# A change to a kernel

A Trainium2 kernel in Tile for eight cores. Each change is traced through the code before it is run; then its result is given, and at the end why.

## The inputs

From the reference program:

~~~python
kernel_name = 'mk_adj_resnorm_d4_adj_r2_2b5698'
~~~

The reference program's inputs, by name, type and shape, before any split over the cores:

~~~text
x: bfloat16 [2048, 64]
adj: bfloat16 [2048, 2048]
L0_gnn_theta: bfloat16 [2]
L0_gnn_W: bfloat16 [64, 64]
L0_gnn_b: bfloat16 [64]
L1_gnn_t: bfloat16 [1]
L2_gnn_W: bfloat16 [128, 64]
L2_gnn_b: bfloat16 [64]
L3_gnn_weight: bfloat16 [64, 64]
~~~

## The kernel

This version passes the check below.

~~~python
from concourse import mybir
import concourse.bass as bass
F32 = mybir.dt.float32
BF = mybir.dt.bfloat16
F16 = mybir.dt.float16
U32 = mybir.dt.uint32
AF = mybir.ActivationFunctionType
ALU = mybir.AluOpType
ET = mybir.EngineType
X = mybir.AxisListType.X
EPS = 1e-5
HALVES = ((0, 64), (64, 128))
def input_shard_spec():
    return {}
def group_slots(eng, pid):
    g = pid // 2
    h1, h0 = g // 2, g % 2
    return [eng.snap(e) for e in (g, h1 * 2 + (1 - h0), (1 - h1) * 2 + h0, (1 - h1) * 2 + (1 - h0))]
def kernel(tc, ins, outs):
    nc = tc.nc
    with tc.sbuf_pool(name="sb", bufs=1) as sb, tc.psum_pool(name="pm", bufs=1) as pm, tc.psum_pool(
        name="px", bufs=2
    ) as px, tc.manual_schedule(engines={ET.PE, ET.DVE, ET.Activation, ET.Pool, ET.SP}):
        _body(tc, nc, ins, outs, sb, pm, px)
def _body(tc, nc, ins, outs, sb, pm, px):
    adj, x, out = ins["adj"], ins["x"], outs[0]
    V, S, G, T = nc.vector, nc.scalar, nc.gpsimd, nc.tensor
    cdr = nc.dram_tensor("cdr", [2, 2048], F32)
    tbl = nc.dram_tensor("tbl", [2048, 256], F16)
    def tl(shape, dt, name):
        return sb.tile(shape, dt, name=name)
    pv = nc.vector.partition_id()
    vg = group_slots(nc.vector, pv)
    vr = [nc.vector.snap(e * 2) for e in vg]
    vown = [nc.vector.snap(pv % 2 * 2 + t) for t in range(2)]
    vsib = [nc.vector.snap(2 - pv % 2 * 2 + t) for t in range(2)]
    wr = tl([64, 3, 64], BF, "wr")
    w0 = tl([64, 64], BF, "w0")
    xo = tl([128, 2, 64], BF, "xo")
    th = tl([128, 2], BF, "th")
    S.dma_start(out=th[:], in_=ins["L0_gnn_theta"][:].unsqueeze(0).broadcast_to([128, 2]))
    S.dma_start(out=wr[:, 2, :], in_=ins["L3_gnn_weight"][:, :])
    ones = tl([128, 128], F32, "ones")
    G.memset(ones[:], 1.0)
    idf = tl([128, 128], F32, "idf")
    G.affine_select(out=idf[:], in_=ones[:], compare_op=ALU.is_equal, fill=0.0, base=0, pattern=[[-1, 128]], channel_multiplier=1)
    G.dma_start(out=wr[:, 0:2, :], in_=ins["L2_gnn_W"][:, :].rearrange("(h k) f -> k h f", k=64))
    G.dma_start(out=w0[:], in_=ins["L0_gnn_W"][:, :])
    gz = tl([128, 8], U32, "gz")
    for i in range(8):
        G.memset(gz[:, i : i + 1], 256 * i)
    e1 = tl([128, 1], F32, "e1")
    G.memset(e1[:], EPS)
    E = tl([128, 2, 128, 4], F16, "E")
    G.memset(E[:], 0.0)
    bb0 = tl([128, 64], BF, "bb0")
    bb2 = tl([128, 64], BF, "bb2")
    zb = tl([128, 512], BF, "zb")
    V.memset(zb[:], 0.0)
    idb = tl([128, 128], BF, "idb")
    V.tensor_copy(idb[:], idf[:])
    idh = tl([128, 128], F16, "idh")
    V.tensor_copy(idh[:], idf[:])
    xg = tl([128, 4], U32, "xg")
    for i in range(4):
        V.tensor_copy(xg[:, i : i + 1], gz[:, bass.ds(vr[i], 1)])
    cen = tl([64, 64], F16, "cen")
    V.tensor_scalar(cen[:], idf[0:64, 0:64], -1.0 / 64, None, op0=ALU.add)
    wcat = tl([64, 256], F16, "wcat")
    V.tensor_copy(wcat[:, 0:64], idf[0:64, 0:64])
    ps = nc.sync.partition_id()
    sg = group_slots(nc.sync, ps)
    sown = nc.sync.snap(ps % 2 * 2)
    ssib = nc.sync.snap(2 - ps % 2 * 2)
    adv = adj[:, :].rearrange("(a q) c -> a q c", q=4)
    Ao = [tl([128, 2, 512], BF, f"Ao{c}") for c in range(4)]
    As = [tl([128, 2, 512], BF, f"As{c}") for c in range(4)]
    Ag = [tl([128, 12, 512], BF, f"Ag{c}") for c in range(4)]
    def load(dst, g, q, n, c):
        nc.sync.dma_start(out=dst, in_=adv[bass.ds(sg[g] * 128, 128), q if n == 4 else bass.ds(q, n), bass.ds(sg[c] * 512, 512)])
    def load_rows(c, g, q, n):
        k = 4 * (g - 1) + q
        load(Ag[c][:, k : k + n, :], g, slice(0, 4) if n == 4 else q, n, c)
    def gate(dst):
        G.memset(dst, 0.0)
    for c in range(4):
        load(Ao[c][:], 0, sown, 2, c)
    nc.sync.dma_start(out=xo[:], in_=x[:, :].rearrange("(a q) f -> a q f", q=4)[bass.ds(sg[0] * 128, 128), bass.ds(sown, 2), :])
    load(As[0][:], 0, ssib, 2, 0)
    for q in range(3):
        load_rows(0, 1, q, 1)
    dall = tl([128, 8, 2], F32, "dall")
    vall = tl([128, 8, 2], F32, "vall")
    call = tl([128, 8, 2], F32, "call")
    Yall = [tl([128, 8, 64], F16, f"Yall{t}") for t in range(2)]
    Y3all = [tl([128, 8, 64], F16, f"Y3all{t}") for t in range(2)]
    oall = tl([128, 8, 2, 64], BF, "oall")
    shared = [dall[:], vall[:], call[:], tbl[:, :], Yall[0][:], Yall[1][:], Y3all[0][:], Y3all[1][:], oall[:]]
    with tc.collective(replica_groups=[list(range(8))], shared_outs=shared, sems=10) as cc:
        def bcast(i, dst, src, pat):
            cc.remote_dma_broadcast_einops(dst[:], src[:], remote_sem=cc.sems[i], repeat=pat)
            cc.wait_inc(cc.sems[i], 16, acquire=[dst[:]])
        tg = tl([128, 2], F32, "tg")
        S.activation(tg[:], th[:], AF.Sigmoid)
        t0i = tl([128, 1, 128], F32, "t0i")
        S.activation(t0i[:, 0, :], idf[:], AF.Copy, scale=tg[:, 0:1])
        warm = tl([128, 1], F32, "warm")
        S.activation(warm[:], e1[:], AF.Abs_reciprocal_sqrt)
        def fill(n, nm):
            pf = pm.tile([128, 512], F32, name=nm)
            for _ in range(n):
                T.matmul(pf[:], lhsT=zb[:, 0:128], rhs=zb[:], start=True, stop=True, skip_group_check=True)
        AT = [tl([128, 4, 256], BF, f"AT{g}") for g in range(4)]
        rs = tl([128, 2, 4], F32, "rs")
        junks = [tl([128, 512], BF, f"junk{i}") for i in range(4)]
        wc = tl([64, 256], F16, "wc")
        w0c = tl([64, 256], F16, "w0c")
        w3t = tl([64, 64], F16, "w3t")
        xT = tl([64, 2, 128], BF, "xT")
        tm = tl([128, 2, 256], F16, "tm")
        fill(4, "pm00")
        pz = pm.tile([64, 64], BF, name="pm10")
        T.transpose(pz[:], wr[:, 2, :], idb[0:64, 0:64])
        fill(1, "pm00")
        V.tensor_copy(wcat[:, 64:128], wr[:, 1, :])
        V.tensor_copy(wcat[:, 128:192], wr[:, 0, :])
        V.tensor_copy(w3t[:], pz[:])
        p1 = pm.tile([64, 64], F32, name="pm01")
        T.matmul(p1[:], lhsT=w3t[:], rhs=cen[:], start=True, stop=True)
        dmine = tl([128, 2], F32, "dmine")
        for g in range(4):
            pool, nm = (px, "px") if g < 2 else (pm, f"pm2{g % 2}")
            pt = pool.tile([128, 4, 2, 128], BF, name=nm)
            for q in range(4):
                for it in range(2):
                    T.transpose(pt[:, q, it, :], Ao[g][:, it, q::4], idb[:])
            for t in range(2):
                V.tensor_scalar(junks[2 * (g % 2) + t][:], Ao[g][:, t, :], 1.0, None, op0=ALU.mult, op1=ALU.add, accum_out=rs[:, t, g : g + 1])
            if g == 0:
                V.tensor_copy(wcat[:, 192:256], p1[:])
            if g == 3:
                V.tensor_reduce(dmine[:], rs[:], axis=X, op=ALU.add)
                bcast(0, dall, dmine, "R p f -> S p R f")
                gate(Ag[0][:, 3, 0:1])
                load_rows(0, 1, 3, 1)
                for gg in (2, 3):
                    for q2 in range(4):
                        load_rows(0, gg, q2, 1)
                load(As[1][:], 0, ssib, 2, 1)
                load_rows(1, 1, 0, 2)
            S.copy(AT[g][:], pt[:].rearrange("p a b c -> p a (b c)"))
            if g == 1:
                p1 = pm.tile([64, 256], F32, name="pm11")
                T.matmul(p1[:], lhsT=cen[:], rhs=wcat[:], start=True, stop=True)
                S.copy(wc[:], p1[:])
        Bo = tl([128, 2, 256], F16, "Bo")
        B = tl([128, 14, 256], F16, "B")
        rdo = tl([128, 2], F32, "rdo")
        V.reciprocal(rdo[:], dmine[:])
        rto = tl([128, 2], F32, "rto")
        for t in range(2):
            u = 1 - t
            V.tensor_scalar(Bo[:, t : t + 1, 128 * u : 128 * u + 128], AT[0][:, bass.ds(vown[t], 1), 128 * u : 128 * u + 128], rdo[:, t : t + 1], tg[:, 1:2], op0=ALU.mult, op1=ALU.mult)
        p3 = px.tile([64, 2, 128], BF, name="px")
        for t in range(2):
            T.transpose(p3[:, t, :], xo[:, t, :], idb[:])
        fill(3, "pm00")
        P = [[None, None] for _ in range(4)]
        for c in range(3):
            for t in range(2):
                P[c][t] = pm.tile([128, 512], F32, name=f"pm{c}{t}")
        def rows(c, kt, c0=0, c1=512):
            return As[c][:, kt, c0:c1] if kt < 2 else Ag[c][:, kt - 2, c0:c1]
        def own(c, ts=((0, 1), (1, 0), (0, 0), (1, 1))):
            for kt, t in ts:
                T.matmul(P[c][t][:], lhsT=Bo[:, kt, 128 * t : 128 * t + 128], rhs=Ao[c][:, kt, :], start=kt != t, stop=False, skip_group_check=True)
        def chunk(c, ts, k0, k1=14):
            for kt in range(k0, k1):
                for t in ts:
                    T.matmul(P[c][t][:], lhsT=B[:, kt, 128 * t : 128 * t + 128], rhs=rows(c, kt), start=False, stop=kt == 13, skip_group_check=True)
        for c in range(3):
            own(c, ((0, 1), (1, 0)))
        p2 = px.tile([64, 256], F32, name="px")
        T.matmul(p2[:], lhsT=w0[:], rhs=wc[:], start=True, stop=True)
        ri = tl([128, 16], F32, "ri")
        drel = tl([128, 16], F32, "drel")
        for i in range(4):
            V.tensor_copy(drel[:, 4 * i : 4 * i + 4], dall[:, bass.ds(vr[i], 2), :].rearrange("p s t -> p (s t)"))
        V.reciprocal(ri[:], drel[:])
        dinv = tl([128, 16], F32, "dinv")
        S.activation(dinv[:], drel[:], AF.Abs_reciprocal_sqrt)
        rdt = tl([128, 16], F32, "rdt")
        V.tensor_scalar(rdt[:], ri[:], tg[:, 1:2], None, op0=ALU.mult)
        def mkb_act(k0, k1):
            for kt in range(k0, k1):
                S.activation(B[:, kt, :], AT[(kt + 2) // 4][:, (kt + 2) % 4, :], AF.Copy, scale=rdt[:, kt + 2 : kt + 3])
        def mkb(k0, k1):
            for kt in range(k0, k1):
                V.tensor_scalar(B[:, kt, :], AT[(kt + 2) // 4][:, (kt + 2) % 4, :], rdt[:, kt + 2 : kt + 3], None, op0=ALU.mult)
        def rel(src, name):
            r = tl([128, 16], F32, name)
            for i in range(4):
                V.tensor_copy(r[:, 4 * i : 4 * i + 4], src[:, bass.ds(vr[i], 2), :].rearrange("p s t -> p (s t)"))
            return r
        def hilo(src, name):
            hl = tl([128, 2, 16], BF, name)
            V.tensor_copy(hl[:, 0, :], src)
            V.tensor_tensor(hl[:, 1, :], src, hl[:, 0, :], op=ALU.subtract)
            return hl
        def matvec(hl, name):
            p = px.tile([128, 2, 2], F32, name="px")
            for kt in range(16):
                for t in range(2):
                    T.matmul(p[:, t, :], lhsT=AT[kt // 4][:, kt % 4, 128 * t : 128 * t + 128], rhs=hl[:, :, kt], start=(kt == 0 and t == 0), stop=(kt == 15), skip_group_check=True)
            r = tl([128, 2], F32, name)
            V.tensor_reduce(r[:], p[:], axis=X, op=ALU.add)
            return r
        V.tensor_scalar(rto[:], rdo[:], tg[:, 1:2], None, op0=ALU.mult)
        dhl = hilo(dinv[:], "dhl")
        for t in range(2):
            V.scalar_tensor_tensor(Bo[:, t : t + 1, 128 * t : 128 * t + 128], AT[0][:, bass.ds(vown[t], 1), 128 * t : 128 * t + 128], rto[:, t : t + 1], t0i[:], op0=ALU.mult, op1=ALU.add)
        rsb = tl([128, 2], F32, "rsb")
        V.tensor_copy(rsb[:], rdt[:, bass.ds(vsib[0], 2)])
        for t in range(2):
            V.tensor_scalar(B[:, t : t + 1, :], AT[0][:, bass.ds(vsib[t], 1), :], rsb[:, t : t + 1], None, op0=ALU.mult)
        q1 = matvec(dhl, "q1")
        mkb(2, 4)
        vm = tl([128, 2], F32, "vm")
        V.tensor_tensor(vm[:], q1[:], rdo[:], op=ALU.mult)
        bcast(1, vall, vm, "R p f -> S p R f")
        gate(Ag[1][:, 2, 0:1])
        G.dma_start(out=bb0[:], in_=ins["L0_gnn_b"][:].unsqueeze(0).broadcast_to([128, 64]))
        G.dma_start(out=bb2[:], in_=ins["L2_gnn_b"][:].unsqueeze(0).broadcast_to([128, 64]))
        for gg, q in ((1, 2), (2, 0), (2, 2)):
            load_rows(1, gg, q, 2)
        for c in range(3):
            own(c, ((0, 0), (1, 1)))
        mkb_act(10, 14)
        S.copy(xT[:], p3[:])
        S.copy(w0c[:], p2[:])
        mkb(4, 10)
        dg = tl([128, 2, 128], F16, "dg")
        for t in range(2):
            V.tensor_copy(E[:, t, :, bass.ds(vown[t], 1)], idb[:].unsqueeze(2))
        for t in range(2):
            S.activation(dg[:, t, :], idf[:], AF.Copy, scale=dmine[:, t : t + 1])
        chunk(0, (0, 1), 0, 3)
        dio = tl([128, 2], F32, "dio")
        S.activation(dio[:], dmine[:], AF.Abs_reciprocal_sqrt)
        z1 = tl([128, 2], F32, "z1")
        V.tensor_scalar(z1[:], q1[:], tg[:, 0:1], None, op0=ALU.mult)
        vhl = hilo(rel(vall, "vrel")[:], "vhl")
        q2 = matvec(vhl, "q2")
        z2 = tl([128, 2], F32, "z2")
        V.scalar_tensor_tensor(z2[:], q2[:], tg[:, 1:2], z1[:], op0=ALU.mult, op1=ALU.add)
        z3 = tl([128, 2], F32, "z3")
        V.tensor_tensor(z3[:], z2[:], dio[:], op=ALU.mult)
        z4 = tl([128, 2], F32, "z4")
        V.scalar_tensor_tensor(z4[:], z3[:], 1.0, dmine[:], op0=ALU.add, op1=ALU.mult)
        ic = tl([128, 2], F32, "ic")
        cm = tl([128, 2], F32, "cm")
        S.activation(cm[:], z4[:], AF.Abs_reciprocal_sqrt)
        bcast(2, call, cm, "R p f -> S p R f")
        gate(Ag[1][:, 8, 0:1])
        for q in (0, 2):
            load_rows(1, 3, q, 2)
        nc.sync.dma_start(out=cdr[0, :].rearrange("(r p t) -> p r t", p=128, t=2), in_=call[:])
        nc.sync.dma_start(out=cdr[1, :].rearrange("(g p q) -> p g q", p=128, q=4), in_=call[:].rearrange("p (g s) t -> p g (s t)", s=2))
        cb = [tl([128, 512], F32, f"cb{c}") for c in range(4)]
        load(As[2][:], 0, ssib, 2, 2)
        for gg in range(1, 3):
            load_rows(2, gg, 0, 4)
        for c in range(4):
            h = c // 3
            nc.sync.dma_start(out=cb[c][:], in_=cdr[h : h + 1, bass.ds(sg[c] * 512, 512)].broadcast_to([128, 512]))
        load_rows(2, 3, 0, 4)
        load(As[3][:], 0, ssib, 2, 3)
        for gg in range(1, 4):
            load_rows(3, gg, 0, 4)
        V.reciprocal(ic[:], cm[:])
        chunk(0, (0, 1), 3)
        for t in range(2):
            T.matmul(P[0][t][:], lhsT=dg[:, t, :], rhs=E[:, t, :, :].rearrange("p a b -> p (a b)"), start=False, stop=True, skip_group_check=True)
        p4 = px.tile([128, 2, 256], F32, name="px")
        for t in range(2):
            T.matmul(p4[:, t, :], lhsT=xT[:, t, :], rhs=w0c[:], start=True, stop=True)
        S.copy(tm[:], p4[:])
        tall = tbl[:, :].rearrange("(r p t) f -> p r t f", p=128, t=2)
        inc = cc.remote_dma_broadcast_einops(tall, tm[:], remote_sem=cc.sems[3], repeat="R p t f -> S p R t f")
        cc.wait_inc(cc.sems[3], inc, acquire=[tall])
        th3 = tl([128, 4, 256], F16, "th3")
        nc.sync.dma_start(out=th3[:].rearrange("p (s t) f -> p s (t f)", s=2), in_=tbl[:, :].rearrange("(r p t) f -> p r (t f)", p=128, t=2)[:, bass.ds(sg[3] * 2, 2), :])
        ATa = tl([128, 8, 2, 256], BF, "ATa")
        for i in range(4):
            V.tensor_copy(ATa[:, bass.ds(vr[i], 2), :, :], AT[i][:].rearrange("p (s t) i -> p s t i", s=2))
        xb = tl([128, 2, 64], F32, "xb")
        V.tensor_tensor(xb[:], xo[:], bb0[:].unsqueeze(1).broadcast_to([128, 2, 64]), op=ALU.add)
        xi0 = tl([128, 2, 64], F16, "xi0")
        for t in range(2):
            V.tensor_scalar(xi0[:, t, :], xb[:, t, :], ic[:, t : t + 1], None, op0=ALU.mult)
        chunk(1, (0, 1), 0)
        p5 = px.tile([64, 2, 128], F16, name="px")
        for t in range(2):
            T.transpose(p5[:, t, :], xi0[:, t, :], idh[:])
        xiT = tl([64, 2, 128], F16, "xiT")
        S.copy(xiT[:], p5[:])
        eb = tl([128, 2], F32, "eb")
        V.tensor_scalar(eb[:], z4[:], EPS * EPS / 0.81, None, op0=ALU.mult)
        dgr = tl([128, 2], F32, "dgr")
        V.tensor_scalar(dgr[:], dmine[:], 1.0, 1.0, op0=ALU.add, op1=ALU.max)
        fl = tl([128, 2], F32, "fl")
        V.tensor_tensor(fl[:], dgr[:], dgr[:], op=ALU.mult)
        V.tensor_scalar(fl[:], fl[:], 1e-24, None, op0=ALU.mult)
        W = [tl([128, 2048], F32, f"W{t}") for t in range(2)]
        cv = [tl([128, 24], F32, f"cv{t}") for t in range(2)]
        ev = [tl([128, 24], F32, f"ev{t}") for t in range(2)]
        Gt = [tl([128, 4, 256], F16, f"G{t}") for t in range(2)]
        v8 = [tl([128, 8], F32, f"v8{t}") for t in range(2)]
        xi = [tl([128, 8], U32, f"xi{t}") for t in range(2)]
        xr = [tl([128, 8], U32, f"xr{t}") for t in range(2)]
        def scaled(c, t):
            V.tensor_tensor(
                W[t][:, 512 * c : 512 * c + 512].rearrange("p (s k t) -> p s k t", s=2, t=2),
                P[c][t][:].rearrange("p (k s t) -> p s k t", s=2, t=2),
                cb[c][:].rearrange("p (s k t) -> p s k t", s=2, t=2),
                op=ALU.mult,
            )
        def topk(c, t):
            V.max(cv[t][:, 8 * c : 8 * c + 8], W[t][:, 512 * c : 512 * c + 512])
        def early(t):
            V.max(v8[t][:], cv[t][:])
            V.max_index(xr[t][:], v8[t][:], W[t][:, 0:1536])
            V.tensor_tensor(xi[t][:, 0:4], xr[t][:, 0:4], xg[:, 0:1].broadcast_to([128, 4]), op=ALU.bitwise_xor)
            V.tensor_copy(ev[t][:, 0:4], v8[t][:, 0:4])
            for m in range(4):
                G.indirect_dma_start(out=Gt[t][:, m, :], out_offset=None, in_=tbl[:, :], in_offset=bass.IndirectOffsetOnAxis(ap=xi[t][:, m : m + 1], axis=0))
        for c in (0, 1):
            for t in range(2):
                scaled(c, t)
            for t in range(2):
                topk(c, t)
        for t in range(2):
            chunk(2, (t,), 0)
            scaled(2, t)
            topk(2, t)
            early(t)
        PIECES = (((0, 256), (256, 256)), ((0, 384), (384, 128)))
        Q = [[pm.tile([128, n], F32, name=f"pm{h}{t}") for h, (o, n) in enumerate(PIECES[t])] for t in range(2)]
        x2 = tl([128, 2, 64], F32, "x2")
        ztd = tl([128, 2, 64], F32, "ztd")
        x23 = tl([128, 2, 64], F32, "x23")
        Y = [tl([128, 64], F16, f"Y{t}") for t in range(2)]
        sx = tl([128, 2], F32, "sx")
        junkf = [tl([128, 64], F32, f"junkf{i}") for i in range(4)]
        rr = [tl([128, 1], F32, f"rr{t}") for t in range(2)]
        def half(t, h, k0=0, k1=16):
            o, n = PIECES[t][h]
            for kt in range(k0, min(k1, 2)):
                T.matmul(Q[t][h][:], lhsT=Bo[:, kt, 128 * t : 128 * t + 128], rhs=Ao[3][:, kt, o : o + n], start=kt == 0, stop=False, skip_group_check=True)
            for kt in range(max(k0 - 2, 0), k1 - 2):
                T.matmul(Q[t][h][:], lhsT=B[:, kt, 128 * t : 128 * t + 128], rhs=rows(3, kt, o, o + n), start=False, stop=(kt == 13), skip_group_check=True)
        def cand(t, h):
            o, n = PIECES[t][h]
            V.tensor_tensor(W[t][:, 1536 + o : 1536 + o + n], Q[t][h][:], cb[3][:, o : o + n], op=ALU.mult)
            V.max(ev[t][:, 4 + 8 * h : 12 + 8 * h], W[t][:, 1536 + o : 1536 + o + n])
        pu = [None, None]
        def l0pre(t):
            pu[t] = pm.tile([128, 256], F32, name=f"pm2{t}")
            T.matmul(pu[t][:], lhsT=xiT[:, t, :], rhs=wc[:], start=True, stop=False)
        def l0a(t, eng):
            f8 = sb.tile([128, 8], F32, name=f"f8{t}")
            V.max(f8[:], ev[t][:, 0:20])
            thr = f8[:, 3:4]
            we = sb.tile([128, 4], F32, name=f"we{t}")
            if eng is V:
                V.scalar_tensor_tensor(we[:], ev[t][:, 0:4], thr, ev[t][:, 0:4], op0=ALU.is_ge, op1=ALU.mult)
            else:
                G.tensor_scalar(we[:], ev[t][:, 0:4], thr, None, op0=ALU.is_ge)
                G.tensor_tensor(we[:], we[:], ev[t][:, 0:4], op=ALU.mult)
            M = sb.tile([128, 512], F16, name=f"M{t}")
            for h in range(2):
                w = W[t][:, 1536 + 256 * h : 1792 + 256 * h]
                V.scalar_tensor_tensor(M[:, 256 * h : 256 * h + 256], w, thr, w, op0=ALU.is_ge, op1=ALU.mult)
            dw = sb.tile([128, 4, 128], F16, name=f"dw{t}")
            for m in range(4):
                S.activation(dw[:, m, :], idh[:], AF.Copy, scale=we[:, m : m + 1])
            return M, dw
        def l0t(t, M, copy):
            pt = px.tile([128, 4, 128], F16, name="px")
            for k in range(4):
                T.transpose(pt[:, k, :], M[:, k::4], idh[:])
            MT = sb.tile([128, 4, 128], F16, name=f"MT{t}")
            copy(MT[:, 0:2, :], pt[:, 0:2, :])
            copy(MT[:, 2:4, :], pt[:, 2:4, :])
            return MT
        def l0pe(t, MT, dw):
            for m in range(4):
                T.matmul(pu[t][:], lhsT=dw[:, m, :], rhs=Gt[t][:, m, :], start=False, stop=False)
            for k in range(4):
                T.matmul(pu[t][:], lhsT=MT[:, k, :], rhs=th3[:, k, :], start=False, stop=(k == 3))
        def l0b(t):
            u = pu[t]
            ss = sb.tile([128, 1], F32, name=f"ss{t}")
            ja = sb.tile([128, 64], F32, name=f"ja{t}")
            S.activation(ja[:], u[:, 0:64], AF.Square, scale=((0.81 + EPS) / 64 / 0.81) ** 0.5, accum_out=ss[:])
            S.activation(rr[t][:], ss[:], AF.Abs_reciprocal_sqrt, bias=eb[:, t : t + 1])
            V.tensor_scalar(Y[t][:], u[:, 64:128], rr[t][:], None, op0=ALU.mult)
            bcast(4 + t, Yall[t], Y[t], "R p f -> S p R f")
        def l0z(t):
            u = pu[t]
            V.scalar_tensor_tensor(ztd[:, t, :], u[:, 128:192], rr[t][:], bb2[:], op0=ALU.mult, op1=ALU.add)
            V.scalar_tensor_tensor(ztd[:, t, :], ztd[:, t, :], dgr[:, t : t + 1], Y[t][:], op0=ALU.mult, op1=ALU.add)
            V.tensor_copy(zh[:, t, 0, :], ztd[:, t, :])
            V.tensor_tensor(zh[:, t, 1, :], ztd[:, t, :], zh[:, t, 0, :], op=ALU.subtract)
        def l0x(t):
            u = pu[t]
            S.activation(x2[:, t, :], u[:, 0:64], AF.Copy, scale=rr[t][:])
            S.activation(x23[:, t, :], u[:, 192:256], AF.Copy, scale=rr[t][:])
            S.activation(junkf[t][:], x2[:, t, :], AF.Square, scale=0.125, accum_out=sx[:, t : t + 1])
        zh = tl([128, 2, 2, 64], BF, "zh")
        for h in range(2):
            half(0, h)
            cand(0, h)
        M0, dw0 = l0a(0, V)
        half(1, 0, 0, 12)
        MT0 = l0t(0, M0, S.copy)
        half(1, 0, 12)
        l0pre(0)
        cand(1, 0)
        half(1, 1)
        l0pre(1)
        cand(1, 1)
        l0pe(0, MT0, dw0)
        M1, dw1 = l0a(1, G)
        fill(2, "pm00")
        MT1 = l0t(1, M1, V.tensor_copy)
        l0b(0)
        l0pe(1, MT1, dw1)
        l0z(0)
        l0b(1)
        l0z(1)
        l0x(0)
        l0x(1)
        pa = pm.tile([128, 2, 64], F32, name="pm10")
        def agg(p, t, k, rhs, first, last):
            T.matmul(p[:, t, :], lhsT=ATa[:, k // 2, k % 2, 128 * t : 128 * t + 128], rhs=rhs, start=first, stop=last, skip_group_check=True)
        for r in range(8):
            for t in range(2):
                agg(pa, t, 2 * r, Yall[0][:, r, :], r + t == 0, False)
        fill(3, "pm00")
        for t in range(2):
            for r in range(8):
                agg(pa, t, 2 * r + 1, Yall[1][:, r, :], False, False)
        for h in range(2):
            T.matmul(pa[:], lhsT=idb[:], rhs=zh[:, :, h, :], start=False, stop=h == 1, skip_group_check=True)
        q = tl([128, 2, 64], F16, "q")
        qa = tl([128, 2], F32, "qa")
        qb = tl([128, 2], F32, "qb")
        qc = tl([128, 2], F32, "qc")
        sxe = tl([128, 2], F32, "sxe")
        V.tensor_scalar(sxe[:], sx[:], EPS, None, op0=ALU.add)
        for t in range(2):
            V.tensor_scalar(q[:, t, :], pa[:, t, :], 0.0, 0.0, op0=ALU.max, op1=ALU.add, accum_out=qc[:, t : t + 1])
        k1 = tl([128, 2], F32, "k1")
        V.scalar_tensor_tensor(k1[:], qc[:], 1.0 / 4096, qc[:], op0=ALU.mult, op1=ALU.mult)
        for t in range(2):
            V.scalar_tensor_tensor(junkf[t][:], q[:, t, :], 1.0, q[:, t, :], op0=ALU.mult, op1=ALU.mult, accum_out=qa[:, t : t + 1])
        pq = px.tile([64, 2, 128], F16, name="px")
        for t in range(2):
            T.transpose(pq[:, t, :], q[:, t, :], idh[:])
        qT = tl([64, 2, 128], F16, "qT")
        S.copy(qT[:], pq[:])
        pw = px.tile([128, 2, 64], F32, name="px")
        for t in range(2):
            T.matmul(pw[:, t, :], lhsT=qT[:, t, :], rhs=wc[:, 192:256], start=(t == 0), stop=True, skip_group_check=True)
        rn = tl([128, 2], F32, "rn")
        am = tl([128, 2], F32, "am")
        V.tensor_tensor(am[:], qa[:], fl[:], op=ALU.max)
        S.activation(rn[:], am[:], AF.Abs_reciprocal_sqrt)
        k2 = tl([128, 2], F32, "k2")
        V.scalar_tensor_tensor(k2[:], qa[:], 1.0 / 64, k1[:], op0=ALU.mult, op1=ALU.subtract)
        for t in range(2):
            V.scalar_tensor_tensor(junkf[2 + t][:], q[:, t, :], 2.0 / 64, x2[:, t, :], op0=ALU.mult, op1=ALU.mult, accum_out=qb[:, t : t + 1])
        k3 = tl([128, 2], F32, "k3")
        r3 = tl([128, 2], F32, "r3")
        for t in range(2):
            V.scalar_tensor_tensor(k3[:, t : t + 1], k2[:, t : t + 1], rn[:, t : t + 1], qb[:, t : t + 1], op0=ALU.mult, op1=ALU.add)
        for t in range(2):
            S.activation(r3[:, t : t + 1], k3[:, t : t + 1], AF.Abs_reciprocal_sqrt, scale=rn[:, t : t + 1], bias=sxe[:, t : t + 1])
        y3f = tl([128, 2, 64], F32, "y3f")
        for t in range(2):
            V.scalar_tensor_tensor(y3f[:, t, :], pw[:, t, :], rn[:, t : t + 1], x23[:, t, :], op0=ALU.mult, op1=ALU.add)
        Y3 = [tl([128, 64], F16, f"Y3{t}") for t in range(2)]
        for t in range(2):
            V.tensor_scalar(Y3[t][:], y3f[:, t, :], r3[:, t : t + 1], None, op0=ALU.mult)
            bcast(6 + t, Y3all[t], Y3[t], "R p f -> S p R f")
        u3 = tl([128, 2, 64], F32, "u3")
        for t in range(2):
            V.scalar_tensor_tensor(u3[:, t, :], q[:, t, :], rn[:, t : t + 1], x2[:, t, :], op0=ALU.mult, op1=ALU.add)
        mu = tl([128, 2], F32, "mu")
        V.scalar_tensor_tensor(mu[:], qc[:], 1.0 / 64, rn[:], op0=ALU.mult, op1=ALU.mult)
        x3 = tl([128, 2, 64], F16, "x3")
        for t in range(2):
            V.tensor_scalar(x3[:, t, :], u3[:, t, :], mu[:, t : t + 1], r3[:, t : t + 1], op0=ALU.subtract, op1=ALU.mult)
        fill(8, "pm00")
        pb = pm.tile([128, 2, 64], F32, name="pm11")
        T.matmul(pb[:], lhsT=idh[:], rhs=x3[:], start=True, stop=False, skip_group_check=True)
        for u in range(2):
            for t in range(2):
                for r in range(8):
                    agg(pb, t, 2 * r + u, Y3all[u][:, r, :], False, u == 1 and r == 7)
        gs = tl([128, 2], F32, "gs")
        S.activation(junkf[0][:], pb[:, 0, :], AF.Square, scale=0.125, accum_out=gs[:, 0:1])
        S.activation(junkf[1][:], pb[:, 1, :], AF.Square, scale=0.125, accum_out=gs[:, 1:2])
        gr = tl([128, 2], F32, "gr")
        S.activation(gr[:], gs[:], AF.Abs_reciprocal_sqrt, bias=e1[:])
        o = tl([128, 2, 64], BF, "o")
        V.tensor_scalar(o[:, 0, :], pb[:, 0, :], gr[:, 0:1], None, op0=ALU.mult)
        V.tensor_scalar(o[:, 1, :], pb[:, 1, :], gr[:, 1:2], None, op0=ALU.mult)
        for h, (a, b) in enumerate(HALVES):
            bcast(8 + h, oall[a:b], o[a:b], "R p t f -> S p R t f")
    for h, (a, b) in enumerate(HALVES):
        (nc.sync, nc.scalar)[h].dma_start(
            out=out[:, :].rearrange("(g p q) f -> p g (q f)", p=128, q=4)[a:b],
            in_=oall[a:b].rearrange("p (g s) t f -> p g (s t f)", s=2),
        )
~~~

## The check

Each version is built for the chip and then run in the instruction-level simulator with its race detector on. The run must end, and the outputs must be finite and agree with the reference within bounds. A version can fail by a data race, a semaphore race, a deadlock, NaN or inf, wrong values, a read of memory that it has not written, or a refusal by the build. The simulator fills memory that was never written with NaN and refuses most reads of bytes that still belong to an earlier tile. Tile gives a tile its slot at its first write; tiles of one tag take their slots in the order in which the code first writes them, while other ready work may be reordered; a deadlock over slots is found when the kernel is built.

## Change 1, to the kernel above

~~~diff
--- before.py
+++ after.py
@@ -161,7 +161,7 @@
         for t in range(2):
             u = 1 - t
             V.tensor_scalar(Bo[:, t : t + 1, 128 * u : 128 * u + 128], AT[0][:, bass.ds(vown[t], 1), 128 * u : 128 * u + 128], rdo[:, t : t + 1], tg[:, 1:2], op0=ALU.mult, op1=ALU.mult)
-        p3 = px.tile([64, 2, 128], BF, name="px")
+        p3 = pm.tile([64, 2, 128], BF, name="pm10")
         for t in range(2):
             T.transpose(p3[:, t, :], xo[:, t, :], idb[:])
         fill(3, "pm00")
@@ -180,7 +180,7 @@
                     T.matmul(P[c][t][:], lhsT=B[:, kt, 128 * t : 128 * t + 128], rhs=rows(c, kt), start=False, stop=kt == 13, skip_group_check=True)
         for c in range(3):
             own(c, ((0, 1), (1, 0)))
-        p2 = px.tile([64, 256], F32, name="px")
+        p2 = pm.tile([64, 256], F32, name="pm20")
         T.matmul(p2[:], lhsT=w0[:], rhs=wc[:], start=True, stop=True)
         ri = tl([128, 16], F32, "ri")
         drel = tl([128, 16], F32, "drel")
@@ -235,9 +235,9 @@
             load_rows(1, gg, q, 2)
         for c in range(3):
             own(c, ((0, 0), (1, 1)))
-        mkb_act(10, 14)
         S.copy(xT[:], p3[:])
         S.copy(w0c[:], p2[:])
+        mkb_act(10, 14)
         mkb(4, 10)
         dg = tl([128, 2, 128], F16, "dg")
         for t in range(2):
~~~

### Trace

1. The diff, in order.
   - Hunk 1: `p3`, [64, 2, 128] BF, moves from pool `px` (tag `px`, `bufs=2`) to pool `pm` (tag `pm10`, `bufs=1`).
   - Hunk 2: `p2`, [64, 256] F32, moves from `px` to `pm` under tag `pm20`.
   - Hunk 3: `mkb_act(10, 14)` moves below `S.copy(xT[:], p3[:])` and `S.copy(w0c[:], p2[:])` on the Activation queue.
   - No semaphore, index or shape changes.

2. Space. The tags of `pm` are `pm00`, `pm01`, `pm10`, `pm11`, `pm20` and `pm21`, which is six banks, and `px` has two. That makes eight, the bank count the Trainium skill's PSUM page gives per partition. `p3` takes 2·128·2 = 512 bytes and `p2` takes 256·4 = 1024 bytes, each under 2 KiB. No new tag appears, so no bank is added.

3. Hunk 1, tag `pm10`. Its holders in first-write order are: `pz` (`name="pm10"`), `p3`, `P[1][0]` (`f"pm{c}{t}"` with c=1, t=0), then `Q[0][1]` (named `f"pm{h}{t}"`, h=1, t=0), and finally `pa`. `pz` is last read by `V.tensor_copy(w3t[:], pz[:])`, which precedes the row-sum loop on Vector. So `p3` gets its slot at the two transposes of `xo`.

4. Question: can `P[1][0]` get `pm10` after `p3`? Its first write is in `own(1, ((0, 1), (1, 0)))`, second trip, kt=1, t=0. It needs `S.copy(xT[:], p3[:])` done. From the row-sum loop on, Activation's earlier work is the `AT` copies, the `wc` copy and `dinv`. `dinv` needs `drel`, which Vector copies from `dall` after broadcast 0, and `dmine` does not depend on any matmul of `own`. Vector reaches `drel` after the `Bo` scaling, before `matvec`. None of these needs a PE instruction past `own(1)`, so PE merely stalls until that copy runs. This place closes: a stall, with an exit.

5. Hunk 3. In the old order `mkb_act(10, 14)` stood first; it reads `AT[3]` and `rdt`, both produced before `matvec`. Its outputs `B[:, 10..13, :]` are first read by `chunk(0, (0, 1), 3)`, later on PE. Moving it below two copies changes no operand, yet it now follows `S.copy(w0c[:], p2[:])`, so it inherits any wait on `p2`.

6. Hunk 2, tag `pm20`. Holders in first-write order: `pt` for g=2 (`f"pm2{g % 2}"`), read last by `S.copy(AT[2]...)`; then the two that compete, `P[2][0]` (c=2, t=0) and `p2`. The code runs
   `for c in range(3): own(c, ((0, 1), (1, 0)))`
   before `T.matmul(p2[:], lhsT=w0[:], rhs=wc[:], start=True, stop=True)`. First trip c=0 writes `P[0][1]`, `P[0][0]`; c=1 writes `P[1][1]`, `P[1][0]`; last trip c=2 writes `P[2][1]` with kt=0, then `P[2][0]` with kt=1. So `P[2][0]` takes the one `pm20` slot, with `p2` next in line. The `tile()` calls stand in the same order.

7. Question: when is `P[2][0]` released? Its later accessors are `own(c, ((0, 0), (1, 1)))` at c=2, `chunk(2, (0,), 0)` with kt 0 to 13, and the Vector read in `scaled(2, 0)`. The release depends on every one of them.

8. Can these run before the `p2` matmul? The context is `tc.manual_schedule(engines={ET.PE, ...})`, which names PE, so its queue keeps code order. The second `own(2, ...)` and all of `chunk(2, (0,), 0)` are PE instructions after the `p2` matmul. Thus `p2` waits for the release of `P[2][0]`, that release waits for `scaled(2, 0)`, which waits for matmuls queued behind `p2`. The circle has no other entry: with `bufs=1` no second slot exists.

9. Remaining effects. `w0c` feeds `p4`, then `tm` and the `tbl` broadcast, all behind the same block. The `px` tag simply loses two holders, so `matvec` finds its slots free. `fill(3, "pm00")` precedes `P[0][0]` and is untouched.

10. Weighing. `p3` on `pm10` is sound, since the copy that reads it off needs no PE instruction from its successor's first write on. `p2` on `pm20` asks for a slot whose holder is an open accumulation that PE completes only later. That is certain on every schedule with PE in code order, and precedes any numeric effect. The forecast is a slot deadlock, found when the kernel is built.

Verdict before the run: it deadlocks (chance of passing: 3 in 100).

### Result

The version deadlocked.

~~~text
concourse.bass_interp.DeadlockException: Deadlock detected!
Tile pm20_311 (needed by I-312, InstMatmult from kernel.py::184) is waiting for a slot of tag 'pm20' (without tag= or offset=, a tile's tag is its name) of pool 'pm' (bufs=1); all of that tag's slots are held by pm20_303.
If the tiles on a line above must be live at the same time, raise bufs= for their tag or give some of them another tag.
Core 0, ins I-335, InstMatmult from kernel.py::214 deadlocked waiting for instruction I-312, InstMatmult from kernel.py::184 to start in instruction I-335
Core 0, ins I-336, InstMatmult from kernel.py::214 deadlocked waiting for instruction I-335, InstMatmult from kernel.py::214 to start in instruction I-336
Core 0, ins I-337, InstMatmult from kernel.py::214 deadlocked waiting for instruction I-336, InstMatmult from kernel.py::214 to start in instruction I-337
Core 0, ins I-340, InstMatmult from kernel.py::214 deadlocked waiting for instruction I-338, InstMatmult from kernels/tile_own_6
~~~

## Trying a fix

Steps 6 to 8 found this. In the message, `pm20_311`, needed by I-312 at line 184, is `p2`, and the holder `pm20_303` is `P[2][0]`. I-335 at line 214 is a `matvec` matmul queued behind. The message is cut. A repair must write `p2` before `P[2][0]`.

~~~diff
--- before.py
+++ after.py
@@ -179,8 +179,8 @@
                 for t in ts:
                     T.matmul(P[c][t][:], lhsT=B[:, kt, 128 * t : 128 * t + 128], rhs=rows(c, kt), start=False, stop=kt == 13, skip_group_check=True)
+        p2 = pm.tile([64, 256], F32, name="pm20")
+        T.matmul(p2[:], lhsT=w0[:], rhs=wc[:], start=True, stop=True)
         for c in range(3):
             own(c, ((0, 1), (1, 0)))
-        p2 = pm.tile([64, 256], F32, name="pm20")
-        T.matmul(p2[:], lhsT=w0[:], rhs=wc[:], start=True, stop=True)
         ri = tl([128, 16], F32, "ri")
         drel = tl([128, 16], F32, "drel")
~~~

`p2` now follows `pt` of g=2 on `pm20`, and `P[2][0]` waits only for `S.copy(w0c[:], p2[:])`. Activation reaches that copy after `dinv` and `xT`, neither of which needs `own` or `matvec`, because hunk 3 keeps `mkb_act` behind. The new risk is that both copies wait for broadcast 0 while PE stalls, but that broadcast needs no matmul of `own` or `matvec`. The bank total stays eight, so a pass is likely. Chance of passing: 92 in 100.

The patched version passed the check.

The pass confirms that writing `p2` first ends the deadlock, and shows no second fault; it was not run on a chip. All of the change stays. `P[2][0]` now waits for the `w0c` copy, an overlap given up. "must write `p2` before `P[2][0]`" is too strong: a `px` slot would serve. "because hunk 3 keeps `mkb_act` behind" is no reason: `mkb_act` needs neither `own` nor `matvec`.

## Why change 1 failed

The rule: without `tag=` or `offset=`, a tile's tag is its name, and with `bufs=1` its next tile waits until every access of the holder is done. An open accumulation keeps its slot until its last read, here `scaled(2, 0)`. Before the change `p2` sat on `px`, with two slots, whose earlier `pt` tiles are released by the `AT[0]` and `AT[1]` copies.

On a chip. The build stops while the instructions are being ordered, so no program exists and nothing reaches a chip.

The trace in hindsight. Steps 6 to 8 decided it and hold. The recounts hold: six `pm` tags plus two `px` slots make eight banks, `p3` takes 512 bytes and `p2` 1024. The first PE instruction that the message lists as held behind I-312 is a `matvec` matmul, ahead of the `own` and `chunk` matmuls that step 8 names. The patched version keeps `p3` on `pm10`, which supports step 4's claim of a stall with an exit, and keeps the moved `mkb_act` of step 5.

To carry over. When a temporary PSUM tile is moved to a single-slot tag, list that tag's holders in first-write order and check that no access of the previous holder sits behind the temporary's first write on an engine kept in code order, or waits for work that does. Check the same for the temporary's own accesses against the first write of the tile that follows it on the tag.
